# A change to a kernel

A Trainium2 kernel in raw Bass for eight cores. Each change is traced through the code before it is run; then its result is given, and at the end why.

## The inputs

From the reference program:

~~~python
kernel_name = 'mk_sandwich_d1_jaxref_1024_bdba94'
def setup_inputs(seed: int = 0):
    np.random.seed(seed)
    _w = jnp.asarray
    def _L0_attn_setup():
        import jax, jax.numpy as jnp
        import numpy as np
        B, S, H = (8, 2048, 1024)
        key = jax.random.key(seed)
        k1, k2, k3 = jax.random.split(key, 3)
        x = jax.random.normal(k1, (B, S, H), dtype=jnp.float32)
        W_qkv = jax.random.normal(k2, (3 * H, H), dtype=jnp.float32) / np.sqrt(H)
        W_out = jax.random.normal(k3, (H, H), dtype=jnp.float32) / np.sqrt(H)
        return {'x': x, 'W_qkv': W_qkv, 'W_out': W_out}
    _L0_attn_in = _L0_attn_setup()
    def _L0_ffn_setup():
        import jax, jax.numpy as jnp
        import numpy as np
        NUM_EXPERTS = 8
        TOP_K = 2
        key = jax.random.key(seed)
        ks = jax.random.split(key, 4)
        B, S, H, F = (4, 4096, 1024, 4096)
        x = jax.random.normal(ks[0], (B, S, H), dtype=jnp.float32)
        router_w = jax.random.normal(ks[1], (H, NUM_EXPERTS), dtype=jnp.float32) * 0.02
        w1 = jax.random.normal(ks[2], (H, F), dtype=jnp.float32) * 0.02
        b1 = jnp.zeros((F,), dtype=jnp.float32)
        w2 = jax.random.normal(ks[3], (F, H), dtype=jnp.float32) * 0.02
        b2 = jnp.zeros((H,), dtype=jnp.float32)
        return {'x': x, 'router_w': router_w, 'w1': w1, 'b1': b1, 'w2': w2, 'b2': b2}
    _L0_ffn_in = _L0_ffn_setup()
    _d = {
        "L0_attn_x": _L0_attn_in["x"],
        "L0_attn_W_qkv": _L0_attn_in["W_qkv"],
        "L0_attn_W_out": _L0_attn_in["W_out"],
        "L0_ffn_router_w": _L0_ffn_in["router_w"],
        "L0_ffn_w1": _L0_ffn_in["w1"],
        "L0_ffn_b1": _L0_ffn_in["b1"],
        "L0_ffn_w2": _L0_ffn_in["w2"],
        "L0_ffn_b2": _L0_ffn_in["b2"],
    }
    _x0 = _d["L0_attn_x"]
    _d["L0_attn_x"] = jax.random.normal(jax.random.fold_in(jax.random.key(seed), 1), (4, 4096, 1024), dtype=_x0.dtype)
    del _x0
    return _d
~~~

## The kernel

This version passes the check below.

~~~python
import numpy as np
import ml_dtypes
import concourse.bass as bass
import concourse.mybir as mybir
from concourse.bass_utils import run_bass_kernel_spmd
F32 = mybir.dt.float32
BF16 = mybir.dt.bfloat16
AF = mybir.ActivationFunctionType
ALU = mybir.AluOpType
AX = mybir.AxisListType.X
H = 1024
HC = 8
TQ = 2048
NQT = 16
NQG = 4
TKV = 4096
NKT = 32
FF = 4096
NFC = 32
NTP = 18
ENGINES = ("sync", "gpsimd", "vector", "scalar", "tensor")
SEM_OF = {"vector": "vS", "scalar": "sS", "tensor": "tS", "gpsimd": "gS"}
RING = {"sync": ("ySy", 16), "gpsimd": ("yGp", 24)}
SEM_NAMES = (["vS", "sS", "tS", "gS"]
             + [f"ySy{i}" for i in range(16)]
             + [f"yGp{i}" for i in range(24)])
class Queues:
    def __init__(self):
        self.items = {e: [] for e in ENGINES}
        self.count = {n: 0 for n in SEM_NAMES}
        self.issued = {"sync": 0, "gpsimd": 0}
    def put(self, eng, fn, after=(), sig=True):
        name = SEM_OF[eng] if sig else None
        if sig:
            self.count[name] += 1
        self.items[eng].append((tuple(t for t in after if t), fn, name, 1))
        return (name, self.count[name]) if sig else None
    def dma(self, eng, fn, after=()):
        base, size = RING[eng]
        k = self.issued[eng]
        self.issued[eng] += 1
        name = f"{base}{k % size}"
        turn = [(name, self.count[name])] if self.count[name] else []
        self.count[name] += 16
        self.items[eng].append((tuple(t for t in after if t) + tuple(turn),
                                fn, name, 16))
        return (name, self.count[name])
    def now(self, eng):
        n = SEM_OF[eng]
        return (n, self.count[n]) if self.count[n] else None
    def emit(self, block, sems):
        for eng in ENGINES:
            def body(e, items=self.items[eng]):
                seen = {}
                for after, fn, name, inc in items:
                    for s, v in after:
                        if v > seen.get(s, 0):
                            e.wait_ge(sems[s], v)
                            seen[s] = v
                    ins = fn(e)
                    if name is not None:
                        ins.then_inc(sems[name], inc)
            getattr(block, eng)(body)
def build_program():
    nc = bass.Bass("TRN2", target_bir_lowering=False)
    def dram(name, shape, dt, kind="ExternalInput"):
        return nc.dram_tensor(name, shape, dt, kind=kind).ap()
    xo = dram("xo", [TQ, H], F32)
    xr = dram("xr", [TQ, H], F32)
    wq = dram("wq", [H, H], F32)
    wk = dram("wk", [H, H], F32)
    wv = dram("wv", [H, H], F32)
    wo = dram("wo", [H, H], F32)
    w1 = dram("w1", [H, FF], F32)
    w2 = dram("w2", [FF, H], F32)
    b1r = dram("b1r", [128, 32], F32)
    b2t = dram("b2t", [128, H], F32)
    rwr = dram("rwr", [128, 64], F32)
    idb = dram("idb", [128, 128], BF16)
    y = dram("y", [TQ, H], F32, "ExternalOutput")
    qs = dram("qs", [NQT, 128, H], BF16, "Internal")
    x2s = dram("x2s", [NQT, 128, H], F32, "Internal")
    xns = dram("xns", [TQ, H], BF16, "Internal")
    Q = Queues()
    V = lambda fn, after=(), sig=True: Q.put("vector", fn, after, sig)
    A = lambda fn, after=(), sig=True: Q.put("scalar", fn, after, sig)
    G = lambda fn, after=(), sig=True: Q.put("gpsimd", fn, after, sig)
    DS = lambda o, i, after=(): Q.dma(
        "sync", lambda e, o=o, i=i: e.dma_start(o, i), after)
    DG = lambda o, i, after=(): Q.dma(
        "gpsimd", lambda e, o=o, i=i: e.dma_start(o, i), after)
    DT = lambda o, i, after=(): Q.dma(
        "sync", lambda e, o=o, i=i: e.dma_start_transpose(o, i), after)
    def MM(o, l, m, first, last, after=(), sig=False):
        return Q.put("tensor", lambda e, o=o, l=l, m=m, f=first, s=last:
                     e.matmul(o, l, m, start=f, stop=s), after, sig)
    def TP(o, i, after=(), sig=False):
        return Q.put("tensor", lambda e, o=o, i=i:
                     e.transpose(o, i, ident[:, :]), after, sig)
    KB = 1024
    arena = nc.alloc_sbuf_tensor("arena", [128, 212800], mybir.dt.uint8)
    base = nc.sbuf_base - 212800
    def at(name, cols, dt, off):
        return nc.alloc_sbuf_tensor_at(name, [128, cols], dt,
                                       offset=base + off)
    R1, R2 = 0, 64 * KB
    T1, T2, AM, BM = 128 * KB, 144 * KB, 160 * KB, 176 * KB
    ST, QT, SM = 192 * KB, 200 * KB, 204 * KB
    xnT = at("xnT", HC * TKV, BF16, R1)
    w1b = at("w1b", HC * FF, BF16, R1)
    xn = at("xn", NKT * H, BF16, R2)
    w2b = at("w2b", NFC * H, BF16, R2)
    wqb = at("wqb", HC * H, BF16, T1)
    wkb = at("wkb", HC * H, BF16, T2)
    wvb = at("wvb", HC * H, BF16, T1)
    wob = at("wob", HC * H, BF16, T2)
    am = at("am", HC * H, BF16, AM)
    bm = at("bm", HC * H, BF16, BM)
    qst = [at(f"qst{n}", 4 * H, BF16, o)
           for n, o in enumerate((ST, BM, BM + 8 * KB))]
    pb = [at(f"pb{p}", TKV, BF16, T1 + p * 8 * KB) for p in range(2)]
    pT = [at(f"pT{p}", NKT * 128, BF16, T2 + p * 8 * KB) for p in range(2)]
    xf = [at(f"xf{p}", H, F32, AM + p * 4 * KB) for p in range(3)]
    xnb = [at(f"xnb{p}", H, BF16, AM + 12 * KB + p * 2 * KB) for p in range(2)]
    ub = [at(f"ub{p}", H, BF16, ST + p * 2 * KB) for p in range(2)]
    uT = [at(f"uT{p}", H, BF16, ST + 4 * KB + p * 2 * KB) for p in range(2)]
    qt = [at(f"qt{p}", H, BF16, QT + p * 2 * KB) for p in range(2)]
    x2T = [at(f"x2T{p}", HC * 512, BF16, T1 + p * 8 * KB) for p in range(2)]
    h1 = [at("h1a", 16 * 512, BF16, T2), at("h1b", 16 * 512, BF16, BM)]
    x2r = [at(f"x2r{p}", H, F32, AM + p * 4 * KB) for p in range(2)]
    yt = [at(f"yt{p}", H, F32, AM + 8 * KB + p * 4 * KB) for p in range(2)]
    b2b = at("b2b", H, F32, ST)
    small = [SM]
    def sm(name, cols, dt=F32):
        t = at(name, cols, dt, small[0])
        small[0] += (cols * (4 if dt is F32 else 2) + 31) // 32 * 32
        assert small[0] <= 212800
        return t
    ident = sm("ident", 128, BF16)
    eps = sm("eps", 1)
    mhalf = sm("mhalf", 1)
    b1f = sm("b1f", 32)
    rwb = sm("rwb", 64, BF16)
    st = sm("st", 4 * 12)
    mva = sm("mva", 2 * NKT)
    rsa = sm("rsa", NKT)
    nma = sm("nma", NKT)
    nmx = sm("nmx", 8)
    lsm = sm("lsm", 8)
    esm = sm("esm", 8)
    cfs = sm("cfs", 8)
    lws = sm("lws", 8)
    nmi = sm("nmi", 2)
    lsu = sm("lsu", 2)
    lin = sm("lin", 2)
    st1 = sm("st1", 2 * 12)
    st2 = sm("st2", 2 * 12)
    mv1 = sm("mv1", 2 * 2)
    mv2 = sm("mv2", 2 * 2)
    rs1 = sm("rs1", 2)
    rs2 = sm("rs2", 2)
    nm1 = sm("nm1", 2)
    nm2 = sm("nm2", 2)
    rl = sm("rl", 32)
    rmx = sm("rmx", 4)
    rex = sm("rex", 32)
    rsu = sm("rsu", 4)
    rt8 = sm("rt8", 32)
    rw4 = sm("rw4", 8)
    sc = sm("sc", 2 * 4)
    s2 = sm("s2", 2 * 4)
    ve = sm("ve", 2)
    sr = sm("sr", 2)
    pAll = nc.alloc_psum_tensor("pAll", [128, 4096], F32)
    bank = [pAll[:, b * 512:(b + 1) * 512] for b in range(8)]
    pair = [pAll[:, b * 1024:(b + 1) * 1024] for b in range(4)]
    tbank = [pAll[:, b * 512:(b + 1) * 512].bitcast(BF16) for b in range(8)]
    t_eps = V(lambda e: e.memset(eps[:, :], 1e-5))
    t_mh = V(lambda e: e.memset(mhalf[:, :], -0.5))
    t_tab = A(lambda e: e.activation(rex[:, 0:1], eps[:, 0:1], AF.Ln),
              [t_eps])
    t_q, t_k, t_x = [], [[], []], []
    def fetch_x(t):
        src = xo if t < NQT else xr
        row = (t % NQT) * 128
        t_x.append(DG(xn[:, t * H:(t + 1) * H], src[row:row + 128, :]))
    t_id = DS(ident[:, :], idb[:, :])
    t_b1 = DS(b1f[:, :], b1r[:, :])
    for c in range(HC):
        row = slice(c * 128, (c + 1) * 128)
        t_q.append(DG(wqb[:, c * H:(c + 1) * H], wq[row, :]))
        t_k[0].append(DG(wkb[:, c * H:c * H + 512], wk[row, 0:512]))
    for c in range(HC):
        row = slice(c * 128, (c + 1) * 128)
        t_k[1].append(DG(wkb[:, c * H + 512:(c + 1) * H], wk[row, 512:H]))
        if c == 3:
            fetch_x(0)
    for t in range(1, NQT):
        fetch_x(t)
    t_xT = [None] * NKT
    def keys(t):
        return xnT[:, t * H:(t + 1) * H].rearrange("p (c k) -> p c k", c=HC)
    def keys4(t, c, n=4):
        return xnT[:, t * H:(t + n) * H].rearrange(
            "p (t c k) -> p c t k", t=n, c=HC)[:, c]
    t_ln = [None] * NKT
    t_rs = {}
    units = [[t] for t in range(8)] + [[t, t + 1] for t in range(8, NKT, 2)]
    def columns(u, buf):
        t = units[u]
        return buf[:, t[0]:t[-1] + 1]
    def moments(u):
        t = units[u]
        return mva[:, 2 * t[0]:2 * t[-1] + 2].rearrange("p (t k) -> p t k",
                                                        k=2)
    def stats_x(u):
        agg = []
        for t in units[u]:
            s = (t % 4) * 12
            xt = xn[:, t * H:(t + 1) * H]
            a = V(lambda e, s=s, xt=xt: e.bn_stats(st[:, s:s + 6],
                                                   xt[:, 0:512]), [t_x[t]])
            b = V(lambda e, s=s, xt=xt: e.bn_stats(st[:, s + 6:s + 12],
                                                   xt[:, 512:1024]))
            agg.append(V(lambda e, s=s, t=t: e.bn_aggr(
                mva[:, 2 * t:2 * t + 2], st[:, s:s + 12]), [a, b]))
        mv, r = moments(u), columns(u, rsa)
        a = A(lambda e: e.activation(r, mv[:, :, 1], AF.Ln, bias=eps[:, 0:1]),
              agg + [t_eps])
        t_rs[u] = A(lambda e: e.activation(r, r, AF.Exp, scale=-0.5), [a])
    def apply_x(u):
        mv, r, m = moments(u), columns(u, rsa), columns(u, nma)
        a = V(lambda e: e.scalar_tensor_tensor(m, mv[:, :, 0], -1.0, r,
                                               ALU.mult, ALU.mult), [t_rs[u]])
        for t in units[u]:
            xt = xn[:, t * H:(t + 1) * H]
            t_ln[t] = V(lambda e, xt=xt, t=t: e.tensor_scalar(
                xt, xt, rsa[:, t:t + 1], nma[:, t:t + 1], ALU.mult, ALU.add),
                [a])
            if t >= NTP:
                t_xT[t] = DT(keys(t), xt, [t_ln[t]])
    units_done = [0]
    applied = [0]
    def norm_apply():
        if applied[0] < units_done[0]:
            apply_x(applied[0])
            applied[0] += 1
    def norm_next():
        u = units_done[0]
        stats_x(u)
        if applied[0] < u:
            norm_apply()
        units_done[0] += 1
    free = {}
    def transpose_x(t):
        b = 6 + t % 2
        for j in range(HC):
            tok = TP(tbank[b][:, j * 128:(j + 1) * 128],
                     xn[:, t * H + j * 128:t * H + (j + 1) * 128],
                     [t_ln[t], t_id, free[b]] if j == 0 else (), j == HC - 1)
        dst = keys(t)
        src = tbank[b].rearrange("p (c t) -> p c t", c=HC)
        t_xT[t] = free[b] = A(lambda e: e.copy(dst, src), [tok])
    t_am = [[None] * HC, [None] * HC]
    def am_part(i, half, c, b, aft):
        return MM(bank[b], wqb[:, c * H + i * 128:c * H + (i + 1) * 128],
                  wkb[:, c * H + half * 512:c * H + (half + 1) * 512],
                  c == 0, c == HC - 1, aft, c == HC - 1)
    def am_out(i, half, b, done):
        o = am[:, i * H + half * 512:i * H + (half + 1) * 512]
        if half == 1 or i % 2 == 0:
            t = A(lambda e: e.mul(o, bank[b], 0.03125), [done])
        else:
            t = V(lambda e: e.tensor_scalar(o, bank[b], 0.03125, None,
                                            ALU.mult), [done])
        t_am[half][i] = free[b] = t
    for c in range(HC):
        for i in range(HC):
            tok = am_part(i, 0, c, i, [t_q[c], t_k[0][c]] if i == 0 else ())
            if c == HC - 1:
                am_out(i, 0, i, tok)
    norm_next()
    for c in range(HC):
        for i in range(4):
            aft = [t_k[1][c]] if i == 0 else []
            if c == 0:
                aft.append(free[i])
            tok = am_part(i, 1, c, i, aft)
            if c == HC - 1:
                am_out(i, 1, i, tok)
    norm_apply()
    for i in range(4, HC):
        b = i if i < 6 else i - 6
        for c in range(HC):
            tok = am_part(i, 1, c, b, [free[b]] if c == 0 else ())
        if i == 4:
            transpose_x(0)
            norm_next()
            am_out(i, 1, b, tok)
        elif i == 5:
            am_out(i, 1, b, tok)
            norm_next()
        elif i == 6:
            am_out(i, 1, b, tok)
            transpose_x(1)
        else:
            norm_next()
            norm_apply()
            am_out(i, 1, b, tok)
    t_amm = tok
    t_v, t_o = [], []
    for c in range(0, HC, 2):
        t_v.append(DG(
            wvb[:, c * H:(c + 2) * H].rearrange("p (c o) -> p c o", c=2),
            wv[c * 128:(c + 2) * 128, :].rearrange("(c p) o -> p c o", p=128),
            [t_amm]))
        t_o.append(DG(
            wob[:, c * H:(c + 2) * H].rearrange("p (c o) -> p c o", c=2),
            wo[c * 128:(c + 2) * 128, :].rearrange("(c p) o -> p c o", p=128),
            [t_amm]))
    for t in range(NQT, NKT):
        fetch_x(t)
    t_rw = DG(rwb[:, :], rwr[:, :])
    t_qt, t_s = {}, {}
    def load_q(i):
        t_qt[i] = DS(qt[i % 2][:, :], qs[i],
                     [t_qs[i], t_s.get((i - 2, 3))])
    t_qs = [None] * NQT
    rot = [2]
    def next_free():
        b = rot[0] % 6
        rot[0] += 1
        return b
    def q_part(g, j, b, t0, n):
        for i in range(HC):
            aft = []
            if i == 0:
                aft = t_xT[4 * g + t0:4 * g + t0 + n]
                if t0 == 0:
                    aft.append(free[b])
            if g == 0 and t0 == 0 and j % 4 == 0:
                aft.append(t_am[j // 4][i])
            tok = MM(bank[b][:, t0 * 128:(t0 + n) * 128],
                     am[:, i * H + j * 128:i * H + (j + 1) * 128],
                     keys4(4 * g + t0, i, n),
                     i == 0, i == HC - 1, aft, i == HC - 1)
        return tok
    def q_out(g, j, b, tok, toks):
        o = qst[g % 3][:, :].rearrange("p (k j t) -> p k j t", k=4,
                                       j=HC)[:, :, j]
        s = bank[b].rearrange("p (k t) -> p k t", k=4)
        war = t_qs[4 * (g - 3)] if g >= 3 else None
        free[b] = A(lambda e: e.copy(o, s), [tok, war])
        toks.append(free[b])
    def store_q(g, toks):
        d = DS(qs[4 * g:4 * g + 4].rearrange("k p f -> p k f"),
               qst[g % 3][:, :].rearrange("p (k f) -> p k f", k=4), toks)
        for k in range(4):
            t_qs[4 * g + k] = d
    t_bm = []
    def form_b(n):
        hc, half = n // 2, n % 2
        b = next_free()
        for c in range(HC):
            aft = [free[b]] if c == 0 else []
            if n == 0:
                aft += [t_v[c // 2], t_o[c // 2]]
            tok = MM(bank[b], wvb[:, c * H + hc * 128:c * H + (hc + 1) * 128],
                     wob[:, c * H + half * 512:c * H + (half + 1) * 512],
                     c == 0, c == HC - 1, aft, c == HC - 1)
        o = bm[:, hc * H + half * 512:hc * H + (half + 1) * 512]
        free[b] = A(lambda e: e.copy(o, bank[b]), [tok, t_qs[4], t_qs[8]])
        t_bm.append(free[b])
    norm_at = {0: (4, 5, 6), 1: (0, 3, 6), 3: (4, 7)}
    for g in range(NQG):
        toks = []
        if g == 0:
            three = [next_free() for j in range(3)]
            q_part(0, 0, three[0], 0, 2)
            transpose_x(2)
            transpose_x(3)
            norm_next()
            q_part(0, 1, three[1], 0, 2)
            q_part(0, 2, three[2], 0, 2)
            for j, b in enumerate(three):
                q_out(0, j, b, q_part(0, j, b, 2, 2), toks)
            transpose_after = (2, 4, 5, 6)
            norm_next()
            transpose_x(4)
        else:
            transpose_after = (0, 2, 4, 6)
        if g == 2:
            norm_apply()
        for j in range(3 if g == 0 else 0, HC):
            if j in norm_at.get(g, ()):
                norm_next()
            b = next_free()
            q_out(g, j, b, q_part(g, j, b, 0, 4), toks)
            if g < 3 and j in transpose_after:
                transpose_x(4 * (g + 1) + transpose_after.index(j))
        if g < 3:
            store_q(g, toks)
        if g == 1:
            load_q(0)
            load_q(1)
    rot[0] = 2
    for n in range(16):
        if n in (1, 4, 6, 8, 11, 13):
            norm_next()
        elif n == 14:
            norm_apply()
        form_b(n)
        if n in (1, 3):
            transpose_x(NQT + n // 2)
    t_bmm = Q.now("tensor")
    store_q(3, toks)
    t_xf = {}
    t_exp, t_cf, t_resc, t_pT = {}, {}, {}, {}
    t_rows = []
    t_ctx, t_ub, t_uT, t_out = {}, {}, {}, {}
    t_x2, t_x2s, t_xnb, t_xns = {}, {}, {}, {}
    t_rstd = {}
    pair_free = {}
    out_free = [free[6], free[7]]
    def load_x(i):
        t_xf[i] = DG(xf[i % 3][:, :], xo[i * 128:(i + 1) * 128, :],
                     [t_x2s.get(i - 3), t_xnb.get(i - 3), t_qs[NQT - 1]])
    def scores(i, c):
        p = i % 2
        wide = i in (1, NQT - 1) and c == 2
        pr = 3 if wide else c % 2
        aft = [t_qt[i]]
        if i == 0:
            aft += t_xT[8 * c:8 * c + 8]
        if i == 0 and c < 2:
            aft += [free[2 * pr], free[2 * pr + 1]]
        elif wide:
            aft += out_free
        else:
            aft.append(pair_free[pr])
        for j in range(HC):
            for hf in range(2):
                k = c * 1024 + hf * 512
                tok = MM(bank[2 * pr + hf], qt[p][:, j * 128:(j + 1) * 128],
                         keys4(k // 128, j),
                         j == 0, j == HC - 1,
                         aft if j == 0 and hf == 0 else (),
                         j == HC - 1 and hf == 1)
        t_s[(i, c)] = tok
        n = nmx[:, p * 4 + c:p * 4 + c + 1]
        mx = V(lambda e: e.tensor_reduce(n, pair[pr], AX, ALU.max,
                                         negate=True),
               [tok, t_cf.get(i - 2)])
        o = pb[p][:, c * 1024:(c + 1) * 1024]
        l = lsm[:, p * 4 + c:p * 4 + c + 1]
        pair_free[pr] = t_exp[(i, c)] = A(
            lambda e: e.activation(o, pair[pr], AF.Exp, bias=n, accum_out=l),
            [mx, t_bmm, t_cf.get(i - 2), t_pT.get(i - 2)])
        if wide:
            out_free[:] = [t_exp[(i, c)]]
    def softmax_tail(i):
        p = i % 2
        sl = slice(p * 4, p * 4 + 4)
        nm_, l_, e_, c_, w_ = (x[:, sl] for x in (nmx, lsm, esm, cfs, lws))
        mi, su, li = (x[:, p:p + 1] for x in (nmi, lsu, lin))
        a = V(lambda e: e.tensor_reduce(mi, nm_, AX, ALU.min),
              [t_exp[(i, 3)]])
        a = A(lambda e: e.activation(e_, nm_, AF.Exp, bias=mi, scale=-1.0),
              [a])
        a = V(lambda e: e.tensor_tensor(w_, e_, l_, ALU.mult), [a])
        a = V(lambda e: e.reduce_sum(su, w_, axis=AX), [a])
        a = V(lambda e: e.reciprocal(li, su), [a])
        t_cf[i] = V(lambda e: e.tensor_scalar(c_, e_, li, None, ALU.mult),
                    [a])
    def rescale(i):
        p = i % 2
        t_resc[i] = []
        for c in range(4):
            o = pb[p][:, c * 1024:(c + 1) * 1024]
            t_resc[i].append(V(lambda e, o=o, c=c: e.tensor_scalar(
                o, o, cfs[:, p * 4 + c:p * 4 + c + 1], None, ALU.mult),
                [t_cf[i]]))
    def transpose_p(i):
        p = i % 2
        t_pT[i] = DT(pT[p][:, :].rearrange("p (b q) -> p b q", q=128),
                     pb[p][:, :], t_resc[i] + [t_ctx.get(i - 2), t_bmm])
    def context(i):
        p = i % 2
        for kb in range(NKT):
            for hf in range(2):
                aft = []
                if hf == 0 and kb == 0:
                    aft = [t_pT[i], t_ub.get(i - 1)]
                    if i == 0:
                        aft += [free[4], free[5]]
                tok = MM(bank[4 + hf], pT[p][:, kb * 128:(kb + 1) * 128],
                         xn[:, kb * H + hf * 512:kb * H + (hf + 1) * 512],
                         kb == 0, kb == NKT - 1, aft,
                         hf == 1 and (kb == NKT - 1 or
                                      i == NQT - 1 and kb % 4 == 3))
                if i == NQT - 1 and hf == 1 and kb % 4 == 3:
                    t_rows.append(tok)
        t_ctx[i] = tok
    def copy_u(i):
        o = ub[i % 2][:, :]
        t_ub[i] = A(lambda e: e.copy(o, pair[2]),
                    [t_ctx[i], t_uT.get(i - 2), t_qs[NQT - 1]])
    def transpose_u(i):
        p = i % 2
        t_uT[i] = DT(uT[p][:, :].rearrange("p (b q) -> p b q", q=128),
                     ub[p][:, :], [t_ub[i], t_out.get(i - 2)])
    def out_proj(i):
        p = i % 2
        for j in range(HC):
            for hf in range(2):
                aft = []
                if j == 0 and hf == 0:
                    aft = [t_uT[i]] + out_free
                    if i == 0:
                        aft += t_bm
                tok = MM(bank[6 + hf], uT[p][:, j * 128:(j + 1) * 128],
                         bm[:, j * H + hf * 512:j * H + (hf + 1) * 512],
                         j == 0, j == HC - 1, aft, j == HC - 1 and hf == 1)
        t_out[i] = tok
    def rstd_gp(i, mv, r, after):
        p = i % 2
        a = V(lambda e: e.tensor_scalar(ve[:, p:p + 1],
                                        mv[:, 2 * p + 1:2 * p + 2], 1e-5,
                                        None, ALU.add), after)
        return G(lambda e: e.tensor_tensor(r, ve[:, p:p + 1], mhalf[:, :],
                                           ALU.pow), [a, t_mh])
    def norm_small(i, src, stt, mv, rs, nm, after):
        p = i % 2
        s = p * 12
        a = V(lambda e: e.bn_stats(stt[:, s:s + 6], src[:, 0:512]), after)
        b = V(lambda e: e.bn_stats(stt[:, s + 6:s + 12], src[:, 512:1024]))
        a = V(lambda e: e.bn_aggr(mv[:, 2 * p:2 * p + 2], stt[:, s:s + 12]),
              [a, b])
        r = rs[:, p:p + 1]
        if i >= NQT - 3:
            a = rstd_gp(i, mv, r, [a])
        else:
            a = A(lambda e: e.activation(r, mv[:, 2 * p + 1:2 * p + 2], AF.Ln,
                                         bias=eps[:, 0:1]), [a])
            a = A(lambda e: e.activation(r, r, AF.Exp, scale=-0.5), [a])
        return V(lambda e: e.scalar_tensor_tensor(
            nm[:, p:p + 1], mv[:, 2 * p:2 * p + 1], -1.0, r,
            ALU.mult, ALU.mult), [a])
    def finish_a(i):
        p = i % 2
        x = xf[i % 3][:, :]
        a = norm_small(i, pair[3], st1, mv1, rs1, nm1, [t_out[i]])
        if i >= NQT - 3:
            a = V(lambda e: e.tensor_scalar(x, x, nm1[:, p:p + 1], None,
                                            ALU.add), [a, t_xf[i]])
        else:
            a = A(lambda e: e.activation(x, x, AF.Identity,
                                         bias=nm1[:, p:p + 1]),
                  [a, t_xf[i]])
        t_x2[i] = V(lambda e: e.scalar_tensor_tensor(
            x, pair[3], rs1[:, p:p + 1], x, ALU.mult, ALU.add), [a])
        out_free[:] = [t_x2[i]]
        t_x2s[i] = DG(x2s[i], x, [t_x2[i]])
    def finish_b(i):
        p = i % 2
        x = xf[i % 3][:, :]
        o = xnb[p][:, :]
        a = norm_small(i, x, st2, mv2, rs2, nm2, [t_x2[i]])
        if i >= NQT - 3:
            t_xnb[i] = V(lambda e: e.tensor_scalar(
                o, x, rs2[:, p:p + 1], nm2[:, p:p + 1], ALU.mult, ALU.add),
                [a, t_xns.get(i - 2)])
        else:
            t_xnb[i] = A(lambda e: e.activation(
                o, x, AF.Identity, bias=nm2[:, p:p + 1],
                scale=rs2[:, p:p + 1]), [a, t_xns.get(i - 2)])
        t_xns[i] = DG(xns[i * 128:(i + 1) * 128, :], o, [t_xnb[i]])
    t_x2T, t_w1, t_w2, t_f1 = {}, [], [], {}
    def load_x2T(g):
        war = [t_pT[NQT - 2 + g]] + t_w2[5:6] if g < 2 else [t_f1[(g - 2, NFC - 1)]]
        t_x2T[g] = DT(x2T[g % 2][:, :].rearrange("p (c t) -> p c t", t=512),
                      xns[g * 512:(g + 1) * 512, :],
                      [t_xns[4 * g + k] for k in range(4)] + war)
    def load_w1(n, after):
        t_w1.append(DG(
            w1b[:, n * 4096:(n + 1) * 4096].rearrange(
                "p (c f) -> p c f", c=HC),
            w1[:, n * 512:(n + 1) * 512].rearrange("(c p) f -> p c f", p=128),
            [t_s[(NQT - 1, n // 2)], after]))
    def load_w2():
        for n in range(8):
            t_w2.append(DG(
                w2b[:, n * 4 * H:(n + 1) * 4 * H].rearrange(
                    "p (c o) -> p c o", c=4),
                w2[n * 512:(n + 1) * 512, :].rearrange("(c p) o -> p c o",
                                                       p=128),
                [t_rows[n]]))
    load_x(0)
    load_x(1)
    for c in range(4):
        scores(0, c)
    softmax_tail(0)
    rescale(0)
    transpose_p(0)
    for i in range(NQT - 3):
        if i >= 1:
            copy_u(i - 1)
            transpose_u(i - 1)
        scores(i + 1, 0)
        scores(i + 1, 1)
        scores(i + 1, 2)
        if i >= 1:
            out_proj(i - 1)
            finish_a(i - 1)
        scores(i + 1, 3)
        load_q(i + 2)
        if i >= 1:
            finish_b(i - 1)
        load_x(i + 2)
        softmax_tail(i + 1)
        rescale(i + 1)
        context(i)
        transpose_p(i + 1)
    t_h1, t_f2, t_y, t_ys, t_x2r, t_s2 = ({} for _ in range(6))
    f_free = {}
    o_free = {}
    t_b2 = None
    slot = [0]
    def next_bank():
        b = slot[0] % 4
        slot[0] += 1
        return b
    def ffn1(g, fc):
        b = next_bank()
        aft = [f_free[b], t_w1[fc // 4], t_x2T[g]]
        for j in range(HC):
            f = fc // 4 * 4096 + j * 512 + fc % 4 * 128
            tok = MM(bank[b], w1b[:, f:f + 128],
                     x2T[g % 2][:, j * 512:(j + 1) * 512],
                     j == 0, j == HC - 1, aft if j == 0 else (), j == HC - 1)
        t_f1[(g, fc)] = tok
        return lambda: gelu(g, fc, b, tok)
    def gelu(g, fc, b, tok):
        o = h1[fc // 16][:, (fc % 16) * 512:(fc % 16 + 1) * 512]
        war = []
        if g == 0:
            war = [t_ctx[NQT - 2] if fc < 8 else t_ctx[NQT - 1]
                   if fc < 16 else t_out[NQT - 1]]
        f_free[b] = t_h1[(g, fc)] = A(
            lambda e: e.activation(o, bank[b], AF.Gelu_apprx_tanh,
                                   bias=b1f[:, fc:fc + 1]),
            [tok, t_b1] + war)
    def router(g):
        q = g % 2
        b = next_bank()
        for k in range(4):
            for j in range(HC):
                tok = MM(bank[b][:, k * 8:(k + 1) * 8],
                         x2T[q][:, j * 512 + k * 128:j * 512 + (k + 1) * 128],
                         rwb[:, j * 8:(j + 1) * 8], j == 0, j == HC - 1,
                         [f_free[b], t_rw] if k == 0 and j == 0 else (),
                         k == 3 and j == HC - 1)
        v4 = lambda x: x.rearrange("p (t k) -> p t k", k=8)
        wide = lambda x: x.unsqueeze(2).to_broadcast([128, 4, 8])
        lg, ex = v4(rl[:, :]), v4(rex[:, :])
        a = V(lambda e: e.tensor_reduce(rmx[:, :], v4(bank[b][:, 0:32]), AX,
                                        ALU.max), [tok, t_s2.get(g - 1)])
        a = V(lambda e: e.tensor_tensor(lg, v4(bank[b][:, 0:32]),
                                        wide(rmx[:, :]), ALU.subtract), [a])
        f_free[b] = a
        a = A(lambda e: e.activation(rex[:, :], rl[:, :], AF.Exp),
              [a, t_tab])
        a = V(lambda e: e.tensor_reduce(rsu[:, :], ex, AX, ALU.add), [a])
        a = V(lambda e: e.reciprocal(rsu[:, :], rsu[:, :]), [a])
        a = V(lambda e: e.tensor_tensor(lg, ex, wide(rsu[:, :]), ALU.mult),
              [a])
        tops = []
        for k in range(4):
            tops.append(V(lambda e, k=k: e.max(rt8[:, k * 8:(k + 1) * 8],
                                               rl[:, k * 8:(k + 1) * 8]), [a]))
        t8 = v4(rt8[:, :])
        a = V(lambda e: e.tensor_tensor(rsu[:, :], t8[:, :, 0], t8[:, :, 1],
                                        ALU.add), tops)
        a = V(lambda e: e.reciprocal(rsu[:, :], rsu[:, :]), [a])
        a0 = V(lambda e: e.tensor_tensor(rw4[:, 0:4], t8[:, :, 0], rsu[:, :],
                                         ALU.mult), [a])
        a1 = V(lambda e: e.tensor_tensor(rw4[:, 4:8], t8[:, :, 1], rsu[:, :],
                                         ALU.mult), [a])
        s = sc[:, q * 4:(q + 1) * 4]
        z = s2[:, q * 4:(q + 1) * 4]
        a = V(lambda e: e.tensor_tensor(s, rw4[:, 0:4], rw4[:, 4:8], ALU.add),
              [a0, a1])
        t_s2[g] = V(lambda e: e.tensor_tensor(z, s, s, ALU.mult), [a])
    def ffn2_part(g, k, pr, fc, hf):
        aft = [t_h1[(g, fc)]]
        if g == 0:
            aft.append(t_w2[fc // 4])
        if fc == 0:
            aft.append(o_free.get(pr))
            if pr < 2:
                aft += [f_free[2 * pr], f_free[2 * pr + 1]]
        l = h1[fc // 16][:, (fc % 16) * 512 + k * 128:
                         (fc % 16) * 512 + (k + 1) * 128]
        return MM(bank[2 * pr + hf], l,
                  w2b[:, fc * H + hf * 512:fc * H + (hf + 1) * 512],
                  fc == 0, fc == NFC - 1, aft, fc == NFC - 1)
    def ffn2(g, ks, prs):
        for fc in range(NFC):
            for k, pr in zip(ks, prs):
                for hf in range(2):
                    t_f2[(4 * g + k, hf)] = ffn2_part(g, k, pr, fc, hf)
    def ffn2_last(cuts, banks):
        pieces = []
        for c0, c1, b in zip(cuts[:-1], cuts[1:], banks):
            o = bank[b][:, 0:c1 - c0]
            for fc in range(NFC):
                f = (fc % 16) * 512 + 384
                tok = MM(o, h1[fc // 16][:, f:f + 128],
                         w2b[:, fc * H + c0:fc * H + c1],
                         fc == 0, fc == NFC - 1,
                         [t_h1[(3, fc)], o_free[b // 2]], fc == NFC - 1)
            pieces.append((slice(c0, c1), o, tok))
        return pieces
    def load_x2r(t):
        war = [t_y.get(t - 2)]
        if t < 2:
            war += [t_x2s[13 + x] for x in range(3)] + [t_xnb[15]]
        t_x2r[t] = DG(x2r[t % 2][:, :], x2s[t], war + [t_x2s[t]])
    def finish_y(g, k, pr, pieces=None):
        t = 4 * g + k
        p = t % 2
        x, o = x2r[p], yt[p]
        sd, s, w = st1, p * 12, 512
        if pieces:
            sd, s, w = st, 0, 256
        parts = pieces or [(slice(0, 1024), pair[pr], t_f2[(t, 1)])]
        war = [t_x2s[15], t_xns[15], t_xns[14]] if t < 2 else t_ys[t - 2]
        st_done = []
        for c, acc, done in parts:
            a = V(lambda e, c=c, acc=acc: e.tensor_tensor(
                o[:, c], acc, b2b[:, c], ALU.add), [done, t_b2] + war)
            for h in range(c.start // w, c.stop // w):
                st_done.append(V(lambda e, h=h: e.bn_stats(
                    sd[:, s + 6 * h:s + 6 * h + 6],
                    o[:, h * w:(h + 1) * w]), [a]))
        o_free[pr] = a
        if pr < 2:
            f_free[2 * pr] = f_free[2 * pr + 1] = a
        a = V(lambda e: e.bn_aggr(mv1[:, 2 * p:2 * p + 2],
                                  sd[:, s:s + 6 * H // w]), st_done)
        a0 = a
        mean, var = mv1[:, 2 * p:2 * p + 1], mv1[:, 2 * p + 1:2 * p + 2]
        q = (g % 2) * 4 + k
        v_, r_, n_ = (x_[:, p:p + 1] for x_ in (ve, sr, nm1))
        a = V(lambda e: e.tensor_scalar(v_, var, s2[:, q:q + 1], 1e-5,
                                        ALU.mult, ALU.add), [a, t_s2[g]])
        a = G(lambda e: e.tensor_tensor(rs1[:, p:p + 1], v_, mhalf[:, :],
                                        ALU.pow), [a, t_mh])
        centred = []
        if pieces:
            centred = [V(lambda e, c=c: e.tensor_scalar(
                o[:, c], o[:, c], mean, None, ALU.subtract), [a0])
                for c in (slice(0, 512), slice(512, 1024))]
        a = V(lambda e: e.tensor_scalar(r_, rs1[:, p:p + 1], sc[:, q:q + 1],
                                        None, ALU.mult), [a])
        if not centred:
            t_n = V(lambda e: e.scalar_tensor_tensor(
                n_, mean, -1.0, r_, ALU.mult, ALU.mult), [a])
            a = A(lambda e: e.activation(x[:, :], x[:, :], AF.Identity,
                                         bias=n_), [t_n, t_x2r[t]])
        t_ys[t] = []
        for c, acc, done in parts:
            t_y[t] = V(lambda e, c=c: e.scalar_tensor_tensor(
                o[:, c], o[:, c], r_, x[:, c], ALU.mult, ALU.add),
                [a, t_x2r[t]] + centred)
            t_ys[t].append(DS(y[t * 128:(t + 1) * 128, c], o[:, c],
                              [t_y[t]]))
    e = NQT - 1
    copy_u(e - 3)
    transpose_u(e - 3)
    load_q(e)
    for c in range(4):
        scores(e - 1, c)
    softmax_tail(e - 1)
    rescale(e - 1)
    transpose_p(e - 1)
    load_x2T(0)
    for c in range(4):
        scores(e, c)
    f_free = {b: t_exp[(e, 3)] for b in range(4)}
    softmax_tail(e)
    rescale(e)
    context(e - 2)
    copy_u(e - 2)
    transpose_u(e - 2)
    transpose_p(e)
    for n in range(2):
        load_w1(n, t_pT[e - 1])
    out_proj(e - 3)
    finish_a(e - 3)
    finish_b(e - 3)
    for n in range(2, 8):
        load_w1(n, t_pT[e])
    context(e - 1)
    copy_u(e - 1)
    transpose_u(e - 1)
    out_proj(e - 2)
    finish_a(e - 2)
    finish_b(e - 2)
    load_x(e)
    for fc in range(6):
        ffn1(0, fc)()
    context(NQT - 1)
    load_w2()
    copy_u(NQT - 1)
    transpose_u(NQT - 1)
    out_proj(NQT - 2)
    finish_a(NQT - 2)
    finish_b(NQT - 2)
    for fc in range(6, 16):
        ffn1(0, fc)()
    held = [ffn1(0, fc) for fc in (16, 17, 18)]
    out_proj(NQT - 1)
    for h in held:
        h()
    finish_a(NQT - 1)
    finish_b(NQT - 1)
    t_b2 = DS(b2b[:, :], b2t[:, :], [t_out[NQT - 1], t_uT[NQT - 1]])
    o_free = {2: t_ub[NQT - 1], 3: t_x2[NQT - 1]}
    for g in range(4):
        if g + 1 < 4:
            load_x2T(g + 1)
        when = 29 if g == 0 else 22
        for fc in range(19 if g == 0 else 0, when):
            ffn1(g, fc)()
        router(g)
        for fc in range(when, NFC):
            ffn1(g, fc)()
        load_x2r(4 * g)
        load_x2r(4 * g + 1)
        if g == 0:
            ffn2(0, (0, 1), (2, 3))
            for k in range(2):
                finish_y(0, k, 2 + k)
                load_x2r(k + 2)
            for k in (2, 3):
                ffn2(0, (k,), (k - 2,))
                finish_y(0, k, k - 2)
            continue
        for k in range(4):
            pr = 2 + k % 2
            if g == 3 and k == 3:
                finish_y(g, k, pr, ffn2_last((0, 512, 768, 1024), (6, 7, 4)))
            else:
                ffn2(g, (k,), (pr,))
                finish_y(g, k, pr)
            if k < 2:
                load_x2r(4 * g + k + 2)
    ends = [(n, v) for n, v in Q.count.items() if n[0] == "y" and v]
    Q.put("sync", lambda e: e.nop(), ends, sig=False)
    sems = {n: nc.alloc_semaphore(n) for n in SEM_NAMES}
    with nc.Block("init") as b0:
        for n, eng in enumerate(ENGINES):
            def clear(e, own=SEM_NAMES[n::len(ENGINES)]):
                for s in own:
                    e.sem_clear(sems[s])
            getattr(b0, eng)(clear)
    with nc.Block() as block:
        Q.emit(block, sems)
    return nc
def _prep_inputs(L0_attn_x, L0_attn_W_qkv, L0_attn_W_out, L0_ffn_router_w,
                 L0_ffn_w1, L0_ffn_b1, L0_ffn_w2, L0_ffn_b2):
    f32 = np.float32
    x = np.ascontiguousarray(np.asarray(L0_attn_x, dtype=f32))
    Wqkv = np.asarray(L0_attn_W_qkv, dtype=f32)
    Wout = np.asarray(L0_attn_W_out, dtype=f32)
    rw = np.asarray(L0_ffn_router_w, dtype=f32)
    w1 = np.ascontiguousarray(np.asarray(L0_ffn_w1, dtype=f32))
    w2 = np.ascontiguousarray(np.asarray(L0_ffn_w2, dtype=f32))
    b1 = np.asarray(L0_ffn_b1, dtype=f32)
    b2 = np.asarray(L0_ffn_b2, dtype=f32)
    wq_ = np.ascontiguousarray(Wqkv[0::3, :])
    wk_ = np.ascontiguousarray(Wqkv[1::3, :])
    wv_ = np.ascontiguousarray(Wqkv[2::3, :])
    wo_ = np.ascontiguousarray(Wout.T)
    b1r = np.ascontiguousarray(b1.reshape(32, 128).T)
    b2t = np.ascontiguousarray(np.broadcast_to(b2, (128, H)))
    rwr = np.ascontiguousarray(rw.reshape(8, 128, 8).transpose(1, 0, 2)
                               .reshape(128, 64))
    idb = np.eye(128, dtype=ml_dtypes.bfloat16)
    shared = dict(wq=wq_, wk=wk_, wv=wv_, wo=wo_, w1=w1, w2=w2,
                  b1r=b1r, b2t=b2t, rwr=rwr, idb=idb)
    in_maps = []
    for c in range(8):
        b, h = c // 2, c % 2
        m = dict(shared)
        m["xo"] = np.ascontiguousarray(x[b, h * TQ:(h + 1) * TQ, :])
        m["xr"] = np.ascontiguousarray(x[b, (1 - h) * TQ:(2 - h) * TQ, :])
        in_maps.append(m)
    return in_maps
def kernel(L0_attn_x, L0_attn_W_qkv, L0_attn_W_out, L0_ffn_router_w,
           L0_ffn_w1, L0_ffn_b1, L0_ffn_w2, L0_ffn_b2):
    in_maps = _prep_inputs(L0_attn_x, L0_attn_W_qkv, L0_attn_W_out,
                           L0_ffn_router_w, L0_ffn_w1, L0_ffn_b1,
                           L0_ffn_w2, L0_ffn_b2)
    nc = build_program()
    res = run_bass_kernel_spmd(nc, in_maps, core_ids=list(range(8)))
    out = np.empty((4, 4096, 1024), dtype=np.float32)
    for c in range(8):
        b, h = c // 2, c % 2
        out[b, h * TQ:(h + 1) * TQ, :] = res.results[c]["y"]
    return out
~~~

## The check

Each version is built for the chip and then run in the instruction-level simulator with its race detector on. The run must end, and the outputs must be finite and agree with the reference within bounds. A version can fail by a data race, a semaphore race, a deadlock, NaN or inf, wrong values, a read of memory that it has not written, or a refusal by the build. The simulator fills memory that was never written with NaN and refuses most reads of bytes that still belong to an earlier tile.

## Change 1, to the kernel above

~~~diff
--- before.py
+++ after.py
@@ -180,22 +180,31 @@
     t_tab = A(lambda e: e.activation(rex[:, 0:1], eps[:, 0:1], AF.Ln),
               [t_eps])
     t_q, t_k, t_x = [], [[], []], []
-    def fetch_x(t):
+    def fetch_x(t, after=()):
         src = xo if t < NQT else xr
         row = (t % NQT) * 128
-        t_x.append(DG(xn[:, t * H:(t + 1) * H], src[row:row + 128, :]))
+        t_x.append(DG(xn[:, t * H:(t + 1) * H], src[row:row + 128, :], after))
     t_id = DS(ident[:, :], idb[:, :])
     t_b1 = DS(b1f[:, :], b1r[:, :])
+    def fetch_k(c, half):
+        row = slice(c * 128, (c + 1) * 128)
+        k = slice(half * 512, (half + 1) * 512)
+        t_k[half].append(DG(wkb[:, c * H + half * 512:c * H + half * 512 + 512],
+                            wk[row, k]))
     for c in range(HC):
-        row = slice(c * 128, (c + 1) * 128)
-        t_q.append(DG(wqb[:, c * H:(c + 1) * H], wq[row, :]))
-        t_k[0].append(DG(wkb[:, c * H:c * H + 512], wk[row, 0:512]))
-    for c in range(HC):
-        row = slice(c * 128, (c + 1) * 128)
-        t_k[1].append(DG(wkb[:, c * H + 512:(c + 1) * H], wk[row, 512:H]))
+        t_q.append(DG(wqb[:, c * H:(c + 1) * H],
+                      wq[c * 128:(c + 1) * 128, :]))
+        fetch_k(c, c // 4)
         if c == 3:
+            for n in range(4):
+                fetch_k(n, 1)
+    for c in range(4, HC):
+        if c == 7:
+            fetch_x(1)
+        fetch_k(c, 0)
+        if c == 4:
             fetch_x(0)
-    for t in range(1, NQT):
+    for t in range(2, NQT):
         fetch_x(t)
     t_xT = [None] * NKT
     def keys(t):
@@ -262,52 +271,78 @@
         src = tbank[b].rearrange("p (c t) -> p c t", c=HC)
         t_xT[t] = free[b] = A(lambda e: e.copy(dst, src), [tok])
     t_am = [[None] * HC, [None] * HC]
-    def am_part(i, half, c, b, aft):
+    part = [at(f"part{i}", 512, F32, R2 + 32 * KB + i * 2 * KB)
+            for i in range(HC)]
+    rest = [at(f"rest{i}", 512, F32, R2 + 48 * KB + i * 2 * KB)
+            for i in range(4)]
+    t_part = [None] * HC
+    def am_step(i, half, c, b, first, last, aft):
         return MM(bank[b], wqb[:, c * H + i * 128:c * H + (i + 1) * 128],
                   wkb[:, c * H + half * 512:c * H + (half + 1) * 512],
-                  c == 0, c == HC - 1, aft, c == HC - 1)
-    def am_out(i, half, b, done):
-        o = am[:, i * H + half * 512:i * H + (half + 1) * 512]
-        if half == 1 or i % 2 == 0:
-            t = A(lambda e: e.mul(o, bank[b], 0.03125), [done])
+                  first, last, aft, last)
+    def scaled(eng, o, b, tok):
+        if eng == "act":
+            return A(lambda e: e.mul(o, bank[b], 0.03125), [tok])
+        return V(lambda e: e.tensor_scalar(o, bank[b], 0.03125, None,
+                                           ALU.mult), [tok])
+    def am_cols(i, half):
+        return am[:, i * H + half * 512:i * H + (half + 1) * 512]
+    for c in range(4):
+        for i in range(HC):
+            tok = am_step(i, 0, c, i, c == 0, c == 3,
+                          [t_q[c], t_k[0][c]] if i == 0 else ())
+            if c == 3:
+                t_part[i] = free[i] = scaled("dve" if i % 2 else "act",
+                                             part[i][:, :], i, tok)
+    for rows in (range(4), range(4, HC)):
+        for c in range(4):
+            for i in rows:
+                aft = [t_k[1][c]] if i == 0 else []
+                if c == 0:
+                    aft.append(free[i])
+                am_step(i, 1, c, i, c == 0, False, aft)
+    for c in range(4, HC):
+        for i in range(HC):
+            tok = am_step(i, 1, c, i, False, c == HC - 1,
+                          [t_q[c], t_k[1][c]] if i == 0 else ())
+            if c == HC - 1:
+                t_am[1][i] = free[i] = scaled("dve" if i % 2 else "act",
+                                              am_cols(i, 1), i, tok)
+    norm_next()
+    last_bank = (0, 1, 2, 3, 4, 5, 7, 6)
+    t_last = [None] * HC
+    def last_step(i, c):
+        aft = [t_k[0][c]] if i == 0 else []
+        if c == 4:
+            aft.append(free[last_bank[i]])
+        t_last[i] = am_step(i, 0, c, last_bank[i], c == 4, c == HC - 1, aft)
+    def last_out(i):
+        b, o, p = last_bank[i], am_cols(i, 0), part[i][:, :]
+        if i % 2 == 0:
+            t_am[0][i] = free[b] = V(lambda e: e.scalar_tensor_tensor(
+                o, bank[b], 0.03125, p, ALU.mult, ALU.add),
+                [t_last[i], t_part[i]])
         else:
-            t = V(lambda e: e.tensor_scalar(o, bank[b], 0.03125, None,
-                                            ALU.mult), [done])
-        t_am[half][i] = free[b] = t
-    for c in range(HC):
-        for i in range(HC):
-            tok = am_part(i, 0, c, i, [t_q[c], t_k[0][c]] if i == 0 else ())
-            if c == HC - 1:
-                am_out(i, 0, i, tok)
+            r = rest[i // 2][:, :]
+            free[b] = scaled("act", r, b, t_last[i])
+            t_am[0][i] = G(lambda e: e.tensor_tensor(o, r, p, ALU.add),
+                           [free[b], t_part[i]])
+    for c in range(4, 7):
+        for i in range(7):
+            last_step(i, c)
+    norm_apply()
+    transpose_x(0)
     norm_next()
-    for c in range(HC):
-        for i in range(4):
-            aft = [t_k[1][c]] if i == 0 else []
-            if c == 0:
-                aft.append(free[i])
-            tok = am_part(i, 1, c, i, aft)
-            if c == HC - 1:
-                am_out(i, 1, i, tok)
-    norm_apply()
-    for i in range(4, HC):
-        b = i if i < 6 else i - 6
-        for c in range(HC):
-            tok = am_part(i, 1, c, b, [free[b]] if c == 0 else ())
-        if i == 4:
-            transpose_x(0)
-            norm_next()
-            am_out(i, 1, b, tok)
-        elif i == 5:
-            am_out(i, 1, b, tok)
-            norm_next()
-        elif i == 6:
-            am_out(i, 1, b, tok)
-            transpose_x(1)
-        else:
-            norm_next()
+    for i in range(7):
+        last_step(i, 7)
+        if i == 0:
+            last_out(0)
             norm_apply()
-            am_out(i, 1, b, tok)
-    t_amm = tok
+    for c in range(4, HC):
+        last_step(7, c)
+    t_amm = t_last[7]
+    for i in (1, 6, 3, 2, 5, 4, 7):
+        last_out(i)
     t_v, t_o = [], []
     for c in range(0, HC, 2):
         t_v.append(DG(
@@ -319,14 +354,14 @@
             wo[c * 128:(c + 2) * 128, :].rearrange("(c p) o -> p c o", p=128),
             [t_amm]))
     for t in range(NQT, NKT):
-        fetch_x(t)
+        fetch_x(t, t_am[0] if t == NQT else ())
     t_rw = DG(rwb[:, :], rwr[:, :])
     t_qt, t_s = {}, {}
     def load_q(i):
         t_qt[i] = DS(qt[i % 2][:, :], qs[i],
                      [t_qs[i], t_s.get((i - 2, 3))])
     t_qs = [None] * NQT
-    rot = [2]
+    rot = [0]
     def next_free():
         b = rot[0] % 6
         rot[0] += 1
@@ -371,33 +406,52 @@
         o = bm[:, hc * H + half * 512:hc * H + (half + 1) * 512]
         free[b] = A(lambda e: e.copy(o, bank[b]), [tok, t_qs[4], t_qs[8]])
         t_bm.append(free[b])
-    norm_at = {0: (4, 5, 6), 1: (0, 3, 6), 3: (4, 7)}
+    norm_at = {1: (0, 3, 6), 3: (4, 7)}
     for g in range(NQG):
         toks = []
         if g == 0:
-            three = [next_free() for j in range(3)]
-            q_part(0, 0, three[0], 0, 2)
+            first = [(4, 0), (5, 1), (6, 3), (7, 2), (0, 4), (1, 5)]
+            for j, b in first[:3]:
+                q_part(0, j, b, 0, 1)
+            transpose_x(1)
+            q_part(0, 7, 2, 0, 1)
+            norm_next()
+            norm_next()
+            norm_apply()
+            for j, b in first[:4]:
+                q_part(0, j, b, 1, 1)
+            q_part(0, 0, 4, 0, 2)
             transpose_x(2)
-            transpose_x(3)
+            q_part(0, 1, 5, 0, 2)
+            for j, b in first:
+                q_part(0, j, b, 2, 1)
+                if j == 4:
+                    transpose_x(3)
             norm_next()
-            q_part(0, 1, three[1], 0, 2)
-            q_part(0, 2, three[2], 0, 2)
-            for j, b in enumerate(three):
-                q_out(0, j, b, q_part(0, j, b, 2, 2), toks)
-            transpose_after = (2, 4, 5, 6)
+            for n, (j, b) in enumerate(first):
+                q_out(0, j, b, q_part(0, j, b, 3, 1), toks)
+                if n in (1, 3):
+                    norm_next()
+                if n == 2:
+                    transpose_x(4)
+            transpose_x(5)
+            q_out(0, 2, 0, q_part(0, 2, 0, 0, 4), toks)
             norm_next()
-            transpose_x(4)
-        else:
-            transpose_after = (0, 2, 4, 6)
+            transpose_x(6)
+            q_part(0, 3, 1, 0, 2)
+            transpose_x(7)
+            q_out(0, 3, 1, q_part(0, 3, 1, 2, 2), toks)
+            norm_next()
+            rot[0] = 3
         if g == 2:
             norm_apply()
-        for j in range(3 if g == 0 else 0, HC):
+        for j in range(HC if g else 0):
             if j in norm_at.get(g, ()):
                 norm_next()
             b = next_free()
             q_out(g, j, b, q_part(g, j, b, 0, 4), toks)
-            if g < 3 and j in transpose_after:
-                transpose_x(4 * (g + 1) + transpose_after.index(j))
+            if g < 3 and j in (0, 2, 4, 6):
+                transpose_x(4 * (g + 1) + j // 2)
         if g < 3:
             store_q(g, toks)
         if g == 1:
~~~

### Trace

1. Hunks in the diff's order.
- `fetch_x` gains `after`. `fetch_k` replaces the inline loads of wkb, and the order of the loads changes.
- The score-matrix phase is rewritten. New buffers are `part` (8 x 2 KiB at R2+32 KiB) and `rest` (4 x 2 KiB at R2+48 KiB). Banks 0–7 are used, with `last_bank` swapping 6 and 7. There are new VectorE and GPSIMD adds.
- `fetch_x(t, t_am[0] if t == NQT else ())` is the new wait on the second half of xn.
- `rot` starts at 0. The g=0 projection is unrolled with its own order of `q_part`, `transpose_x` and `norm_next`. `norm_at` loses entry 0.

2. Load indices. Does `t_k[half][c]` still name chunk c? The first loop with `c // 4` appends t_k[0] = 0..3 for c=0..3. At c==3 it appends t_k[1] = 0..3. For c=4..7 it appends t_k[1] = 4..7. The second loop appends t_k[0] = 4..7. For xn, tile 0 is appended at c==4, tile 1 at c==7, then 2..15. Every list is in index order.

3. Space under `part` and `rest`. An xn tile is H*2 = 2048 bytes, so `part` covers xn tiles 16–23 and `rest` tiles 24–27. First writers are the `scaled` calls, and nothing wrote those bytes earlier. The later writers are `fetch_x(16)` onward. `fetch_x(16)` waits for all eight `t_am[0]` tokens, which include every read of `part` (VectorE for even i, GPSIMD for odd i) and of `rest`. Tiles 17..27 are issued later on the same queue, behind that blocking wait. The reuse is ordered.

4. Accumulation banks. Pass one runs c=0..3 with half 0 on bank i, and start is `c == 0`. Pass two, c==0, waits `free[i]`, the `scaled` read. Half 1 continues with start False for c=4..7 in the same bank, with no other group opened there. In `last_step`, c==4 waits `free[last_bank[i]]`. For i=0..6 the banks are 0,1,2,3,4,5,7, so `transpose_x(0)` on bank 6 lands on a bank whose `free[6]` is `t_am[1][6]`. `last_step(7, 4)` then waits the copy stored in `free[6]`. Is `t_amm` the last read of wqb and wkb? `t_last[7]` is the last of these matmuls, and the Trainium skill says matmuls complete in program order, so the wvb and wob loads are safe.

5. Operands of the adds. The VectorE `scalar_tensor_tensor` reads one PSUM tensor (`bank[b]`) and one SBUF tensor (`p`), within the limit of one PSUM input. The GPSIMD add takes `r`, `p` and `o`, all SBUF. Both terms carry the factor 0.03125, so the sum is right.

6. Queue cycles. The odd GPSIMD adds sit after the DMAs of tiles 2–15, and those wait at most for ring turns. ScalarE has part, half-1 outputs, Ln/Exp for unit 0, copy 0, Ln/Exp for unit 1, then the rests. Each waits only on earlier work. No cycle appears.

7. g=0 column coverage. j=4,5,6,7 on banks 0,1,3,2 get columns t0=0, then t0=1. j=0,1 on banks 4,5 get t0=0 with n=2. All six get t0=2, then t0=3 inside `q_out`. j=2 takes bank 0 after its `q_out`, with `free[0]` waited. j=3 takes bank 1 in two pairs. j=4 comes first with t0=0 and waits `t_am[1][i]`; j=0 has t0=0 and waits `t_am[0][i]`. These waits are complete.

8. Does each `transpose_x(t)` have a real `t_ln[t]` when the code is built? Its wait list is `[t_ln[t], t_id, free[b]]`, and `put` drops entries that are None. So apply_x of the unit must already have been called. Units 0–7 are single tiles. `norm_next` takes stats of u, then applies one unit only if `applied[0] < u`.
- Call 1: u=0, no apply. `norm_apply`: applied=1, t_ln[0] set. `transpose_x(0)` is fine.
- Call 2: u=1, 1<1 is false. `norm_apply` after `last_out(0)`: applied=2, t_ln[1] set.
- g=0: `transpose_x(1)` is fine.
- Call 3: u=2, 2<2 is false. Call 4: u=3, applies 2. `norm_apply`: applied=4, t_ln[3] set. `transpose_x(2)` and `(3)` are fine.
- Call 5: u=4, 4<4 is false.
- n=1, call 6: u=5, applies 4, applied=5. n=2: `transpose_x(4)` is fine.
- n=3, call 7: u=6, applies 5, applied=6. `transpose_x(5)` is fine.
- After `q_out(0, 2, ...)`, call 8: u=7, applies 6, applied=7. `transpose_x(6)` is fine.
- Next come `q_part(0, 3, 1, 0, 2)` and `transpose_x(7)`. Unit 7 has not been applied, so `t_ln[7]` is None.
- Call 9, after `q_out(0, 3, ...)`: u=8, 7<8, applies 7. Only here is `t_ln[7]` set.

9. Was this so before? In the old code `norm_at[0] = (4, 5, 6)` put the ninth `norm_next` before `q_out` at j=6, and `transpose_x(7)` followed at j=6. So t_ln[7] existed then. The change moved the ninth call behind the transpose.

10. Does another edge order the accesses? The transposes read `xn[:, 7*H ...]` on TensorE and wait only `t_id` and `free[7]`, the copy of tile 5. The write is `tensor_scalar(xt, xt, rsa, nma)` in place on VectorE. It waits `a`, which waits `t_rs[7]`, the Exp of unit 7. That Exp stands on ScalarE before the copies of tiles 6 and 7, so it does not follow the transposes of 7. Between them VectorE has only `stats_x(8)`, waiting on t_x[8] and t_x[9]. No wait on tS after tile 7's transposes is there, so neither order holds.

11. Is the read at least after the load? t_ln[6], waited by tile 6's transposes, follows stats_x(7) on VectorE, which waited t_x[7]. The bytes are written, so no NaN read arises. What the transposes get is raw x, or a mix with normalised x.

12. Remaining places. The later `norm_at` entries match nine calls done and applied=8, so g=1 onward begins from the old state of norms. `transpose_x(8)` comes after call 10 (u=9, applies unit 8), so its token exists.

13. Weighing. The one fault is the missing wait of `transpose_x(7)` on the in-place normalisation of xn tile 7, with TensorE reading and VectorE writing the same SBUF bytes unordered. Wrong keys for tile 7 would follow too, but the race detector should meet the unordered pair first, on any schedule. The forecast is a data race.

Verdict before the run: it fails with a data race (chance of passing: 3 in 100).

### Result

The version failed with a data race.

~~~text
RaceCondition: Single-core race (core 0)
WRITE(xn_45) without proper synchronization with prior op READ(xn_45) which is PE instruction #377, but this WRITE is only synchronized with PE instructions through #360.
Prior Instruction I-3801 :  PE Matmult out=[dt.bfloat16@pAll_set+7168:[[8192, 128], [1, 128]]] in=[dt.bfloat16@ident_80_set:[[128, 128], [1, 128]], dt.bfloat16@xn_45_set+7168:[[32768, 128], [1, 128]]] start_tensor_calc=True stop_tensor_calc=True is_transpose=True tile_size=(128, 128) tile_position=(0, 0) 
Current Instruction I-1108 : DVE TensorScalarPtr out=[dt.bfloat16@xn_45_set+7168:[[32768, 128], [1, 1024]]] in=[dt.bfloat16@xn_45_set+7168:[[32768, 128], [1, 1024]], dt.float32@rsa_87_set+7:[[32, 128], [1, 1]], dt.float32@nma_88_set+7:[[32, 128], [1, 1]]] op0=AluOpType.mult reverse0=False op1=AluOpType.add reverse1=False apply_transpose=False is_tensor_scalar_addr=False is_scalar_tensor_tensor=False is_tensor_tensor_scan=False negate_second_output=False  update:S[vS]++1
~~~

## Trying a fix

Step 8 found this. xn_45_set+7168 is tile 7 (7 * 1024), and rsa_87_set+7 marks its `tensor_scalar`. That write knows PE only through #360, while transpose read #377 is unordered. The repair must create `t_ln[7]` before `transpose_x(7)`; one `norm_apply()` does so.

~~~diff
--- before.py
+++ after.py
@@ -440,4 +440,5 @@
             transpose_x(6)
             q_part(0, 3, 1, 0, 2)
+            norm_apply()
             transpose_x(7)
             q_out(0, 3, 1, q_part(0, 3, 1, 2, 2), toks)
~~~

The eighth `norm_next` leaves eight units done and seven applied, so the added call applies unit 7 and gives the transposes a real token. The ninth `norm_next` then applies nothing, leaving nine done and eight applied as before. Unit 7's Exp is queued ahead of tile 7's copy and needs no later matmul, so no cycle arises. A second fault hidden in the rewritten score phase is the main risk; bank, ring and buffer orders checked by hand all hold. Chance of passing: 90 in 100.

The patched version passed the check.

The run confirms that the one `norm_apply()` gives tile 7's transposes their wait and that no second fault shows in the rewritten phase; the patched version was not run on a chip. This cures the fault: it adds only the true read-after-write order. The loads, banks and projection order of the change all stay. The ninth `norm_next()` now applies nothing, and unit 7 is applied before `stats_x(8)` instead of after it. No other place needs mending.

## Why change 1 failed

The deciding rule comes from the code: `put` keeps only `tuple(t for t in after if t)`, so a token that is still None when the wait list is built is no wait. Before the change, the ninth `norm_next()` at j=6 applied unit 7 ahead of `transpose_x(7)`, and that order of calls was the only protection.

A chip would be exposed too: the Trainium skill's page on the architecture calls unsynchronized access to the same memory a real hazard, and by the code PE can transpose raw or half-normalised x.

The trace in hindsight. Step 8 decided it by counting the `norm_next` and `norm_apply` calls up to `transpose_x(7)`, and step 10 showed that no other edge orders the pair. Both hold, as does step 9's account of the old order. The first result settles that the unordered write to tile 7 is reported as a race, and the patched version's pass shows that one earlier application of unit 7 is enough. The wrong keys of steps 11 and 13 were not observed.

To carry over. When a change reorders calls that lazily fill a token table, count the calls up to each consumer and check that the token it waits on is already set when the wait list is built, because a None entry silently becomes no wait.
